# A change to a kernel

A Trainium2 kernel in raw Bass. Each change is traced through the code before it is run; then its result is given, and at the end why.

## The inputs

From the reference program:

~~~python
kernel_name = 'mk_gnn_preln_d4_gnn_r8_034a32'
~~~

The reference program's inputs, by name, type and shape:

~~~text
x: float32 [6250, 128]
src: int32 [100000]
dst: int32 [100000]
edge_attr_64: float32 [100000, 64]
edge_weight: float32 [100000]
edge_weight1: float32 [100000, 1]
L0_gnn_Wf1: float32 [1, 64]
L0_gnn_bf1: float32 [64]
L0_gnn_Wf2: float32 [64, 64]
L0_gnn_bf2: float32 [64]
L0_gnn_Wi1: float32 [128, 128]
L0_gnn_bi1: float32 [128]
L0_gnn_Wi2: float32 [128, 128]
L0_gnn_bi2: float32 [128]
L0_gnn_gamma: float32 [128]
L0_gnn_beta: float32 [128]
L0_gnn_mov_mean: float32 [128]
L0_gnn_mov_var: float32 [128]
L1_gnn_W: float32 [2, 128, 128]
L1_gnn_att_src: float32 [2, 128]
L1_gnn_att_dst: float32 [2, 128]
L1_gnn_bias: float32 [2, 128]
L1_gnn_gamma: float32 [2, 128]
L1_gnn_beta: float32 [2, 128]
L2_gnn_global_state: float32 [64]
L2_gnn_Wm1: float32 [128, 256]
L2_gnn_bm1: float32 [128]
L2_gnn_Wm2: float32 [128, 128]
L2_gnn_bm2: float32 [128]
L2_gnn_Wu1: float32 [128, 320]
L2_gnn_bu1: float32 [128]
L2_gnn_Wu2: float32 [128, 128]
L2_gnn_bu2: float32 [128]
L2_gnn_ln_g: float32 [128]
L2_gnn_ln_b: float32 [128]
L3_gnn_W: float32 [128, 128]
L3_gnn_att_src: float32 [8, 16]
L3_gnn_att_dst: float32 [8, 16]
L3_gnn_bias: float32 [128]
~~~

## The kernel

This version passes the check below. Parts that the changes do not touch are left out, as marked.

~~~python
from contextlib import ExitStack, contextmanager
import concourse.bass as bass
from concourse import mybir
F32 = mybir.dt.float32
I32 = mybir.dt.int32
BF16 = mybir.dt.bfloat16
ALU = mybir.AluOpType
ACT = mybir.ActivationFunctionType
AX = mybir.AxisListType
P = 128
N = 6250
E = 100000
# ... lines 13 to 19 left out
NBP = GN * NG
FULL = N // P
REST = N - FULL * P
EP, EC = 125, 800
G = 8
MAX_TILES = (E + NODE_TILES * (P - 1)) // P
NT = -(-MAX_TILES // (2 * G)) * 2 * G
ITERS = NT // (2 * G)
SLOTS = NT * P
NTP = NT + G
DEEP = 4
# ... lines 31 to 35 left out
RW = 72
R_DLOC, R_SRC, R_POS, R_W, R_SLOC = 64, 65, 66, 67, 68
# ... lines 38 to 45 left out
class Steps:
    def __init__(self, eng, sem, start=0):
        self.eng, self.sem, self.start, self.n = eng, sem, start, 0
    def then(self, ins):
        ins.then_inc(self.sem, 1)
        self.n += 1
        self.eng.wait_ge(self.sem, self.start + self.n)
def later(i):
    return not (isinstance(i, int) and i == 0)
def looped(eng, n, body):
    body(0, True)
    with eng.Fori(1, n) as i:
        body(i, False)
def gnn(nc, a, out):
    ctx = ExitStack()
    names = [0]
    def sem(name):
        names[0] += 1
        return nc.alloc_semaphore(name=f"{name}_{names[0]}")
    @contextmanager
    def stage_of_work():
        before = nc.snapshot_sems()
# ... lines 68 to 77 left out
    oh_d = dram("onehots", [NT // G, P, G * P])
    turned_d = dram("onehots_turned", [NT // G, P, G * P], BF16)
    tab_d = [dram(f"node_table{i}", [NBP * P, w]) for i, w in enumerate((D + 1, D + 1, D, D + 8))]
    with ctx:
# ... lines 82 to 84 left out
        iota_row = sb("iota_row", [P, P])
# ... lines 86 to 88 left out
        src_ix = sb("src_ix", [P, NT + DEEP * G], I32)
# ... lines 90 to 95 left out
        XI = sb("XI", [P, NBP, D])
# ... lines 97 to 151 left out
        def setup():
            arenas = [[t[:, :, :].rearrange("p b f -> p (b f)"), 0] for t in (Y, XI, H)]
# ... lines 154 to 206 left out
            with stage_of_work():
                attr_in, meta_in, scattered = ([sem(f"{n}{h}") for h in range(2)] for n in ("attr_in", "meta_in", "scattered"))
                tick, cleared, root_asked, root_done, chunk_ready, chunk_steps, x_in, msgs_padded = (
                    sem(n) for n in ("tick", "cleared", "root_asked", "root_done", "chunk_ready", "chunk_steps", "x_in",
                                     "msgs_padded"))
                attr_v = a["edge_attr_64"].rearrange("(p c) w -> p c w", c=EC)
                nodes_in = sem("nodes_in")
                consts, pads, edges_in, weights_in, filled, steps_v, steps_p = (
                    sem("consts"), sem("pads"), sem("edges_in"), sem("weights_in"), sem("filled"),
                    sem("steps_v"), sem("steps_p"))
                loop_a, loop_b, loop_c, counts_ready, offs_in_psum = (
                    sem(n) for n in ("loop_a", "loop_b", "loop_c", "counts_ready", "offs_in_psum"))
                filt_ready, cos_ready, upto_ready, upto_turned, reached_ready, tiles_counted = (
                    sem(n) for n in ("filt_ready", "cos_ready", "upto_ready", "upto_turned", "reached_ready", "tiles_counted"))
                tanh_ready, tanh_used = ([sem(f"{n}{h}") for h in range(2)] for n in ("tanh_ready", "tanh_used"))
                masked_s, slots_s, heads_in, att_ready, filter_taken = (
                    sem(n) for n in ("masked_s", "slots_s", "heads_in", "att_ready", "filter_taken"))
                wT_ready, wT_copied, cvec_ready, steps_a = sem("wT_ready"), sem("wT_copied"), sem("cvec_ready"), sem("steps_a")
                x_zero, bnv, bns = sem("x_zero"), sem("bnv"), sem("bns")
                NW = len(vec) + len(mat) + 7 + 9
                with nc.Block() as block:
                    @block.sync
                    def _(sp):
# ... lines 230 to 232 left out
                        sp.dma_start(wf1, a["L0_gnn_Wf1"].to_broadcast([P, NF])).then_inc(edges_in, 16)
                        sp.dma_start(bf1, a["L0_gnn_bf1"].unsqueeze(0).to_broadcast([P, NF])).then_inc(edges_in, 16)
                        sp.dma_start(bf2, a["L0_gnn_bf2"].unsqueeze(0).to_broadcast([P, NF])).then_inc(edges_in, 16)
                        sp.dma_start(wf2, a["L0_gnn_Wf2"].unsqueeze(0).to_broadcast([P, NF, NF])).then_inc(edges_in, 16)
                        for t, v in vec.values():
                            sp.dma_start(t[:, :], v.unsqueeze(0).to_broadcast([P, D])).then_inc(weights_in, 16)
# ... lines 239 to 253 left out
                        sp.dma_start(rec_d.rearrange("(k p j) w -> p k (j w)", p=P, j=G),
                                     pad_rec[:, :].unsqueeze(1).to_broadcast([P, NT // G, G * RW])).then_inc(filled, 16)
                        msg_v = msg_d.rearrange("(k p j) w -> p k (j w)", p=P, j=G)
                        scatter_rounds = EC // (2 * SC)
                        part = NT // G // scatter_rounds
                        left = NT // G - part * scatter_rounds
                        def pad_messages(k, n):
                            sp.dma_start(msg_v[:, bass.ds(k, n), :],
                                         pad_msg.unsqueeze(1).to_broadcast([P, n, G * MW])).then_inc(msgs_padded, 16)
                        def body(i, first):
                            if not first:
                                pad_messages(i * part, part)
                            for h in range(2):
                                if not first:
                                    sp.wait_ge(scattered[h], i * (16 * SC))
                                sp.dma_start(rec[h][:, :, 0:EA],
                                             attr_v[:, bass.ds((2 * i + h) * SC, SC), :]).then_inc(attr_in[h], 16)
                        looped(sp, scatter_rounds, body)
# ... lines 272 to 276 left out
                    def _(pool):
                        st = Steps(pool, steps_p)
                        st.then(pool.memset(ident[:, :], 0.0))
                        st.then(pool.affine_select(out=ident[:, :], in_=ident[:, :], compare_op=ALU.not_equal, fill=1.0,
                                                   base=0, pattern=[[-1, P]], channel_multiplier=1))
                        st.then(pool.tensor_copy(ident_b[:, :], ident[:, :]))
                        st.then(pool.memset(tri[:, :], 1.0))
                        st.then(pool.affine_select(out=tri[:, :], in_=tri[:, :], compare_op=ALU.is_gt, fill=0.0,
                                                   base=0, pattern=[[1, P]], channel_multiplier=-1))
                        st.then(pool.memset(ones[:, :], 1.0))
                        st.then(pool.memset(src_ix[:, NT:NT + DEEP * G], 0))
                        st.then(pool.iota(iota_row[:, :], [[1, P]], base=0, channel_multiplier=0,
                                          allow_small_or_imprecise_dtypes=True))
                        st.then(pool.iota(iota_t[:, :], [[1, NTP]], base=0, channel_multiplier=0,
                                          allow_small_or_imprecise_dtypes=True))
                        st.then(pool.memset(zero1[:, :], 0.0))
                        pool.sem_inc(consts, 1)
                        pr = pad_rec[:, :].rearrange("p (j w) -> p j w", w=RW)
                        pm = pad_msg[:, :].rearrange("p (j w) -> p j w", w=MW)
                        st.then(pool.memset(pad_rec[:, :], 0.0))
                        st.then(pool.memset(pad_msg[:, :], 0.0))
# ... lines 298 to 303 stand in the diff
                        pool.sem_inc(x_zero, 1)
                        c = D // 8
                        st.then(pool.memset(head_of[:, :], 1.0))
                        st.then(pool.affine_select(out=head_of[:, :], in_=head_of[:, :], compare_op=ALU.is_ge, fill=0.0,
                                                   base=0, pattern=[[-c, 8]], channel_multiplier=1))
                        st.then(pool.affine_select(out=head_of[:, :], in_=head_of[:, :], compare_op=ALU.is_ge, fill=0.0,
                                                   base=c - 1, pattern=[[c, 8]], channel_multiplier=-1))
                        pool.sem_inc(heads_in, 1)
                        def body(i, first):
                            for h in range(2):
                                pool.wait_ge(loop_b, i * 12 + 8)
                                nc.gpsimd.tensor_tensor(cums[h][:, 1, :], cums[h][:, 1, :], eqs[h][:, 1, :], ALU.mult).then_inc(masked_s, 1)
                                pool.wait_ge(masked_s, i * 2 + h + 1)
                                if not (first and h == 0):
                                    pool.wait_ge(slots_s, i * 2 + h)
                                nc.gpsimd.tensor_tensor(pos[1][:, 0:CH], pos[1][:, 0:CH], cums[h][:, 1, :], ALU.add) \
                                    .then_inc(slots_s, 1)
                        looped(pool, NB2 // 2, body)
                        pool.wait_ge(filled, 16)
                        with pool.Fori(0, EC // (2 * SC)) as i:
                            for h in range(2):
# ... lines 325 to 328 left out
                                for j in range(SC):
                                    pool.indirect_dma_start(rec_d, bass.IndirectOffsetOnAxis(ap=ixs[h][:, j:j + 1], axis=0),
# ... lines 331 to 334 left out
                    def _(pe):
                        pe.wait_ge(consts, 1)
                        def body(i, first, last=False):
                            for h in range(2):
                                pe.wait_ge(tanh_ready[h], i * 2 + 2)
                                for q in range(2):
                                    ins = nc.tensor.matmul(bank[6 + q][0:EP, 0:EC // 2], diag[h][0:EP, 0:EP],
                                                           th[h][:, q * (EC // 2):(q + 1) * (EC // 2)],
                                                           start=first and h == 0, stop=last and h == 1)
                                ins.then_inc(tanh_used[h], 1)
# ... lines 345 to 349 left out
                        body(0, True)
                        with pe.Fori(1, NF // 2 - 1) as i:
                            body(i, False)
                        body(NF // 2 - 1, False, True)
# ... lines 354 to 380 left out
                    def _(act):
                        st = Steps(act, steps_a)
                        act.wait_ge(filt_ready, 1)
                        def body(i, first):
                            for h in range(2):
                                if not first:
                                    act.wait_ge(tanh_used[h], i)
                                f = i * 2 + h
                                nc.scalar.activation(diag[h], ident[:, :], ACT.Copy, scale=wf2_sum[:, bass.ds(f, 1)]) \
                                    .then_inc(tanh_ready[h], 1)
                                nc.scalar.activation(th[h], wt, ACT.Tanh, bias=fbias[0:EP, bass.ds(f, 1)],
                                                     scale=fscale[0:EP, bass.ds(f, 1)]).then_inc(tanh_ready[h], 1)
                        looped(act, NF // 2, body)
                        st.then(nc.scalar.activation(cosine, cosine, ACT.Sin, bias=half_pi[0:EP, :], scale=-PI / CUTOFF))
# ... lines 395 to 400 left out
                        st.then(nc.scalar.copy(gs_b, gs_col[:, 0:1].to_broadcast([64, D])))
# ... lines 402 to 406 left out
                        def rounds(lo, hi):
                            def body(i, first):
                                for h in range(2):
                                    if first:
                                        act.wait_ge(cleared, 2)
                                    else:
                                        act.wait_ge(scattered[h], i * (16 * SC))
                                    nc.scalar.copy(rec[h][:, :, EA:EA + 5], meta[:, bass.ds((2 * i + h) * SC, SC), :]) \
                                        .then_inc(meta_in[h], 1)
                                    nc.scalar.copy(ixs[h], row[0][:, bass.ds((2 * i + h) * SC, SC)]).then_inc(meta_in[h], 1)
                            if lo == 0:
                                body(0, True)
                            with act.Fori(max(lo, 1), hi) as i:
                                body(i, False)
# ... lines 421 to 427 left out
                        st.then(nc.scalar.activation(bn_scale[:, :], bn_scale[:, :], ACT.Sqrt, bias=zero1[:, :]))
# ... lines 429 to 432 left out
                        nc.scalar.activation(var[:, :], var[:, :], ACT.Sqrt, bias=zero1[:, :]).then_inc(root_done, 1)
                        rounds(CHUNKS * CR - 2, CHUNKS * CR)
                    @block.vector
                    def _(dve):
                        v = nc.vector
                        st = Steps(dve, steps_v)
                        for h in range(2):
                            v.memset(rec[h][:, :, EA:RW], 0.0).then_inc(cleared, 1)
                        dve.wait_ge(nodes_in, 32)
                        dve.wait_ge(consts, 1)
                        for q in range(2):
# ... lines 444 to 446 left out
                            st.then(v.tensor_copy(meta[:, :, 4 * q:4 * q + 1], row[q][:, :].unsqueeze(2)))
                        st.then(v.tensor_copy(meta[:, :, 1:2], node[1].unsqueeze(2)))
                        def count_round(i, first):
                            for h in range(2):
                                for q in range(2):
                                    if not first:
                                        dve.wait_ge(loop_a, i * 4 + 2 * h + q - 3)
                                    b = i * 2 + h
                                    v.tensor_scalar(equal[2 * h + q], key[q], iota_row[0:EP, bass.ds(b, 1)], 0.0,
                                                    ALU.is_equal, ALU.add, accum_out=count[q][:, bass.ds(b, 1)]).then_inc(loop_a, 1)
                        looped(dve, NB2 // 2, count_round)
# ... lines 458 to 478 left out
                        def slot_round(i, c, count, base, helped):
                            at = bass.ds(c * CH, CH)
                            mine = slice(0, 1 if helped else 2)
                            def step(n, work):
                                for h in range(2):
                                    work(h, eqs[h], cums[h], bass.ds(i * 2 + h, 1))
                                dve.wait_ge(count, base + n)
                            def equal_to(h, eq, cum, b):
                                if helped and later(i):
                                    dve.wait_ge(slots_s, i * 2 + h - 1)
                                v.tensor_scalar(eq, keys[:, :, at], iota_row[0:EP, b], None, ALU.is_equal).then_inc(count, 1)
# ... lines 490 to 497 left out
                            def gather_slots(h, eq, cum, b):
                                v.tensor_tensor(slots[:, mine, at], slots[:, mine, at], cum[:, mine, :], ALU.add) \
                                    .then_inc(count, 1)
                                dve.wait_ge(count, base + 11 + h)
                            step(2, equal_to)
                            step(6, running_count)
                            step(8, carry_on)
                            step(10, mask)
                            step(12, gather_slots)
                        def slot_rows(c, then):
                            at = bass.ds(c * CH, CH)
# ... lines 509 to 516 left out
                            then(v.tensor_scalar(meta[:, at, 2:3], row[1][:, at].unsqueeze(2), 0.0, None, ALU.add))
# ... lines 518 to 520 left out
                        looped(dve, NB2 // 2 // unroll,
                               lambda i, first: [slot_round(i * unroll + k, 0, loop_b, (i * unroll + k) * 12, True)
# ... lines 523 to 529 left out
                        for q in range(2):
                            at = slice(q * (EC // 2), (q + 1) * (EC // 2))
                            st.then(v.scalar_tensor_tensor(meta[:, at, 3:4], bank[6 + q][0:EP, 0:EC // 2].unsqueeze(2),
# ... lines 533 to 586 left out
        class Dense:
            def __init__(self, work, roots=0, on_pool=None):
                steps, pool_steps, pool_done, asked, done = (
                    sem(n) for n in ("dense_steps", "pool_steps", "pool_done", "asked", "done"))
                self.pool_done, self.asked, self.done, self.n = pool_done, asked, done, 0
                with nc.Block() as block:
# ... lines 593 to 602 left out
                    def _(act):
                        for n in range(roots):
                            act.wait_ge(asked, n + 1)
                            nc.scalar.activation(var[:, :], var[:, :], ACT.Sqrt, bias=zero1[:, :]).then_inc(done, 1)
# ... lines 607 to 624 left out
        def node_product(srcs, ws, after, before=None, normed=None, cols=D, w2=None, bias=None, store=None,
                         behind=None):
            k = len(srcs)
            norm_done, ready, turned, turned_sb, in_hid, hid_ready, prod, taken, steps, stored = (
                sem(n) for n in ("norm_done", "ready", "turned", "turned_sb", "in_hid", "hid_ready", "prod", "taken", "steps", "stored"))
            turns = 2 if k == 1 else 1
            with nc.Block() as block:
# ... lines 632 to 662 left out
                def _(pe):
# ... lines 664 to 675 left out
                    def first(g):
# ... lines 677 to 683 left out
                    def last(g):
# ... lines 685 to 700 left out
                    for g in range(NG):
                        if w2 is not None:
                            first(g)
                        if g + 1 < NG:
                            turn(g + 1)
                        last(g)
                @block.scalar
                def _(act):
# ... lines 709 to 722 left out
                    for g in range(NG):
                        if normed and g + 2 < NG:
                            normed(g + 2).then_inc(norm_done, 1)
                        if w2 is not None:
# ... lines 727 to 729 left out
                            nc.scalar.activation(hid[:, :], bank[2][:, :], ACT.Relu, bias=bias[:, 0:1]).then_inc(hid_ready, 1)
                        if g + 1 < NG:
                            copy(g + 1)
        def softplus_product(src, w1, bias, w2, before, after):
            flat = [t[:, :, :].rearrange("p b f -> p (b f)") for t in (XI, Y)]
            words = GN * P
            ready, turned, turned_sb, in_hid, z_out, absolute, exps, logs, halves, prod, taken, steps = (
                sem(n) for n in ("ready", "turned", "turned_sb", "in_hid", "z_out", "absolute", "exps", "logs", "halves",
# ... lines 738 to 740 left out
            with nc.Block() as block:
                @block.vector
                def _(dve):
# ... lines 744 to 749 left out
                    for g in range(NG):
# ... lines 751 to 753 left out
                        v.tensor_scalar(flat[0][:, g * words:(g + 1) * words], bank[2 + g % 2][:, :], bias[:, 0:1], None,
# ... lines 755 to 792 left out
                def _(act):
# ... lines 794 to 799 left out
                    for g in range(NG):
# ... lines 801 to 804 left out
                        nc.scalar.activation(flat[1][:, g * words:(g + 1) * words], bank[2 + g % 2][:, :], ACT.Abs,
                                             bias=bias[:, 0:1]).then_inc(absolute, 1)
                    act.wait_ge(absolute, NG)
                    for n in range(2):
                        nc.scalar.activation(flat[1][:, half[n]], flat[1][:, half[n]], ACT.Exp, bias=zero1[:, :], scale=-1.0) \
                            .then_inc(exps, 1)
                    for n in range(2):
                        act.wait_ge(exps, n + 1)
                        nc.scalar.activation(flat[1][:, half[n]], flat[1][:, half[n]], ACT.Ln, bias=one1[:, :]).then_inc(logs, 1)
        one1 = sb("one1", [P, 1])
        HALVES = ROUNDS * DEEP
        Yflat = Y[:, :, :].rearrange("p b f -> p (b f)")
        oh = [Yflat[:, q * G * P:(q + 1) * G * P] for q in range(DEEP)]
        ohT = [oh[2 + h] for h in range(2)]
        ixr = [sb(f"ixr{q}", [P, G], I32) for q in range(DEEP)]
        ring = rows + [Yflat[:, 4 * G * P + h * G * AW:4 * G * P + (h + 1) * G * AW].rearrange("p (j w) -> p j w", j=G)
                       for h in range(DEEP - 2)]
        z = [sb(f"z{h}", [P, G, 8]) for h in range(2)]
        adc = sb("adc", [P, NBP * 48], BF16)
        turned_buf = sb("turned_buf", [P, DEEP * G * P // 2])
        words = G * P // 2
        ohbT = [turned_buf[:, q * words:(q + 1) * words].bitcast(BF16) for q in range(DEEP)]
        attrT = [turned_buf[0:EA, h * G * P:(h + 1) * G * P] for h in range(2)]
        pk = sb("pk", [P, G, 16])
        poolt, spt = sem("pool_tick"), sem("sync_tick")
# ... lines 830 to 838 stand in the diff
                tiles[0:1, bass.ds(n * G, G)], engines=[engine], min_val=0,
                max_val=(NODE_TILES - 1) * (AW if tiles is not tile_of_d else 1),
                skip_runtime_bounds_check_because="setup cuts them at NODE_TILES - 1")[1]
        def known(n, least):
            return not isinstance(n, int) or n >= least
        class Places:
            def __init__(self, sets, per_bank):
                self.sets, self.per_bank, self.banks = sets, per_bank, -(-G // per_bank)
            def at(self, q, j, w):
                b = 8 - self.sets * self.banks + q % self.sets * self.banks + j // self.per_bank
                return bank[b][:, j % self.per_bank * AW:j % self.per_bank * AW + w]
        two_sets, one_set = Places(2, 3), Places(1, 2)
        def sum_tiles(pe, n, q, places, onehots, messages, w, added):
            if known(n, places.sets):
                pe.wait_ge(added, (n - places.sets + 1) * G)
            for j in range(G):
                ins = nc.tensor.matmul(places.at(q, j, w), tiles_of_half(onehots)[:, j, :], messages[:, j, 0:w],
                                       start=True, stop=True)
            return ins
        def add_sums(dve, n, q, places, tiles, w, summed, signals, added):
            at = node_tiles(mybir.EngineType.DVE, tiles, n)
            dve.wait_ge(summed, signals)
            for j in range(G):
                acc = sums[j % 2][:, bass.ds(at[j], w)]
                if j >= 2 or known(n, 1):
                    dve.wait_ge(added, n * G + j - 1)
                nc.vector.tensor_tensor(acc, acc, places.at(q, j, w), ALU.add).then_inc(added, 1)
        def ahead(h):
            return (1, 0) if h == 0 else (0, 1)
        def layer0_dst_pass():
            rec_in, scaled, sent, kept, oh_out, turned_out = (
# ... lines 870 to 877 stand in the diff
                def _(sp):
                    def keep_onehots(i, h):
                        sp.wait_ge(oh_ready, 2 * i + h + 1)
                        sp.sem_inc(spt, 1)
                        sp.dma_start(oh_d[bass.ds(2 * i + h, 1)].rearrange("k p w -> (k p) w"), oh[h]) \
                            .then_inc(oh_out[h], 16)
                        sp.wait_ge(narrowed, 4 * i + 2 * h + 2)
                        sp.sem_inc(spt, 1)
                        sp.dma_start(turned_d[bass.ds(2 * i + h, 1)].rearrange("k p w -> (k p) w"), ohbT[h]) \
                            .then_inc(turned_out[h], 16)
                    def body(i, first):
                        for h in range(2):
                            if not first:
                                sp.wait_ge(kept[h], i)
                                sp.sem_inc(spt, 1)
                            sp.dma_start(recs[h][:, :, :].rearrange("p j w -> p (j w)"),
                                         rec_v[bass.ds(2 * i + h, 1)].rearrange("k p w -> (k p) w")).then_inc(rec_in[h], 16)
                            if h:
                                keep_onehots(i, 0)
                            elif not first:
                                keep_onehots(i - 1, 1)
                    looped(sp, ITERS, body)
                    keep_onehots(ITERS - 1, 1)
                    for h in range(2):
                        sp.wait_ge(oh_out[h], 16 * ITERS)
                        sp.wait_ge(turned_out[h], 16 * ITERS)
                @block.vector
                def _(dve):
                    def prepare(i, h):
# ... lines 907 to 917 stand in the diff
                            dve.wait_ge(sent[h], i * (16 * G))
                        nc.vector.tensor_copy(rows[h][:, :, D:D + 1], fields[:, bass.ds(t, G), R_SLOC - EA:R_SLOC - EA + 1]) \
                            .then_inc(scaled[h], 1)
                        nc.vector.tensor_copy(ixr[h][:, :].unsqueeze(2),
                                              fields[:, bass.ds(t, G), R_POS - EA:R_POS - EA + 1]) \
                            .then_inc(scaled[h], 1)
                        dve.wait_ge(pe_done, i * 2 + h + 2)
                        for n in range(2):
                            nc.vector.tensor_tensor(rows[h][:, 4 * n:4 * n + 4, 0:D],
                                                    bank[2 + n][:, :].rearrange("p (j f) -> p j f", f=D),
                                                    fields[:, bass.ds(t + 4 * n, 4), R_W - EA:R_W - EA + 1].to_broadcast([P, 4, D]),
                                                    ALU.mult).then_inc(scaled[h], 1)
                        dve.wait_ge(scaled[h], i * 4 + 4)
# ... lines 931 to 937 stand in the diff
                        for h in range(2):
                            nh, step = ahead(h)
                            if not (last and h == 1):
                                prepare(i + step, nh)
                            finish(i, h)
                    body(0, False)
                    with dve.Fori(1, ITERS - 1) as i:
                        body(i, False)
                    body(ITERS - 1, True)
                    for n in range(2):
                        dve.wait_ge(kept[n], ITERS)
                    nc.vector.tensor_copy(src_ix[:, 0:NT].unsqueeze(2), fields[:, :, 1:2])
                    nc.vector.tensor_tensor(X[:, :, :], X[:, :, :], per_col(bn_shift), ALU.add)
                @block.tensor
                def _(pe):
                    def turn(i, h):
                        pe.wait_ge(oh_ready, 2 * i + h + 1)
                        if later(i) or h:
                            pe.wait_ge(narrowed, i * 4 + 2 * h)
                        for j in range(G):
                            ins = nc.tensor.transpose(bank[j // 4][:, (j % 4) * P:(j % 4) * P + P],
                                                      tiles_of_half(oh[h])[:, j, :], ident[:, :])
                        return ins
                    def pick(i, h):
                        at = node_tiles(mybir.EngineType.PE, tile_of_d, 2 * i + h)
                        if later(i) or h:
                            pe.wait_ge(psum_free, i * 2 + h)
                        for j in range(G):
                            if j % 4 == 0:
                                pe.wait_ge(ohT_ready, i * 4 + 2 * h + j // 4 + 1)
                            ins = nc.tensor.matmul(bank[2 + j // 4][:, (j % 4) * P:(j % 4) * P + P],
                                                   ohT[h][:, j * P:j * P + P], Hflat[:, bass.ds(at[j] * AW, D)],
                                                   start=True, stop=True)
                        ins.then_inc(pe_done, 1)
                    turn(0, 0).then_inc(pe_done, 1)
                    def body(i, last):
                        for h in range(2):
                            nh, step = ahead(h)
                            if not (last and h == 1):
                                turn(i + step, nh)
                            pick(i, h)
                    body(0, False)
                    with pe.Fori(1, ITERS - 1) as i:
                        body(i, False)
                    body(ITERS - 1, True)
# ... lines 983 to 988 stand in the diff
                        act.wait_ge(pe_done, i * 2 + h + 1)
                        for n in range(2):
# ... lines 991 to 997 stand in the diff
                        for h in range(2):
                            pool.wait_ge(scaled[h], i * 4 + 4)
                            pool.sem_inc(poolt, 1)
                            for j in range(G):
                                pool.indirect_dma_start(
                                    msg_d, bass.IndirectOffsetOnAxis(ap=ixr[h][:, j:j + 1], axis=0),
                                    rows[h][:, j, 0:MW], None, bounds_check=SLOTS - 1, oob_is_err=False).then_inc(sent[h], 16)
                    for h in range(2):
                        pool.wait_ge(sent[h], 16 * G * ITERS)
        def layer0_src_pass():
            deep, oh_deep = 8, 4
            msg_in, apart, distance, oh_ready = ([sem(f"{n}{q}") for q in range(deep)] for n in
                                                 ("msg_in", "apart", "distance", "oh_ready"))
            summed, added, odd_cleared = sem("summed"), sem("added"), sem("odd_cleared")
            msg_v = msg_d.rearrange("(k p j) w -> k p (j w)", p=P, j=G)
            places = [XI[:, :, :].rearrange("p b f -> p (b f)"), edge_buf[:, :]]
            sent_msgs = [t[:, q * G * MW:(q + 1) * G * MW] for t in places for q in range(t.shape[1] // (G * MW))][0:deep]
            by_tile = [m.rearrange("p (j w) -> p j w", w=MW) for m in sent_msgs]
            onehots = [oh[q % oh_deep] for q in range(deep)]
            rounds = HALVES // deep
            with nc.Block() as block:
                @block.sync
                def _(sp):
                    def body(i, first):
                        for q in range(deep):
                            n = i * deep + q
                            if not first:
                                sp.wait_ge(summed, n - deep + 1)
                                sp.sem_inc(spt, 1)
                            sp.dma_start(sent_msgs[q], msg_v[bass.ds(n, 1)].rearrange("k p w -> (k p) w")) \
                                .then_inc(msg_in[q], 16)
                    looped(sp, rounds, body)
                @block.gpsimd
                def _(pool):
                    def body(i, first):
                        for q in range(deep):
                            n = i * deep + q
                            if known(n, oh_deep):
                                pool.wait_ge(summed, n - oh_deep + 1)
                                pool.sem_inc(poolt, 1)
                            pool.wait_ge(msg_in[q], i * 16 + 16)
                            pool.sem_inc(poolt, 1)
                            nc.gpsimd.tensor_tensor(tiles_of_half(onehots[q]), iota_row[:, :].unsqueeze(1).to_broadcast([P, G, P]),
                                                    by_tile[q][:, :, D:D + 1].to_broadcast([P, G, P]), ALU.subtract) \
                                .then_inc(apart[q], 1)
                    looped(pool, rounds, body)
                @block.scalar
                def _(act):
                    def body(i, first):
                        for q in range(deep):
                            act.wait_ge(apart[q], i + 1)
                            nc.scalar.activation(onehots[q], onehots[q], ACT.Abs, bias=zero1[:, :]).then_inc(distance[q], 1)
                            act.wait_ge(distance[q], i + 1)
                            nc.scalar.activation(onehots[q], onehots[q], ACT.Relu, bias=one1[:, :], scale=-1.0) \
                                .then_inc(oh_ready[q], 1)
                    looped(act, rounds, body)
                @block.vector
                def _(dve):
                    nc.vector.memset(H[:, :, :], 0.0).then_inc(odd_cleared, 1)
                    dve.wait_ge(odd_cleared, 1)
                    looped(dve, rounds, lambda i, first: [
# ... lines 1059 to 1061 left out
                def _(pe):
                    def body(i, first):
                        for q in range(deep):
                            n = i * deep + q
                            pe.wait_ge(oh_ready[q], i + 1)
                            sum_tiles(pe, n, q, two_sets, onehots[q], by_tile[q], D, added).then_inc(summed, 1)
                    looped(pe, rounds, body)
        def copy_index(r, q, ix_ready):
            nc.scalar.copy(ixr[q][:, :], src_ix[:, bass.ds((r * DEEP + q) * G, G)]).then_inc(ix_ready[q], 1)
        def gather_rows(pool, r, q, first, table, w, summed, signals, ix_ready, rows_in):
            if not first:
# ... lines 1073 to 1076 left out
            for j in range(G):
                pool.indirect_dma_start(ring[q][:, j, 0:w], None, table,
                                        bass.IndirectOffsetOnAxis(ap=ixr[q][:, j:j + 1], axis=0)).then_inc(rows_in[q], 16)
# ... lines 1080 to 1083 left out
        def each_half(eng, body):
            for q in range(DEEP):
                body(0, q, q)
            with eng.Fori(1, ROUNDS - 1) as r:
                for q in range(DEEP):
                    body(r, q, r * DEEP + q)
            for q in range(DEEP):
                body(ROUNDS - 1, q, (ROUNDS - 1) * DEEP + q)
        def exists(n):
            return not isinstance(n, int) or n < HALVES
        def gat_pass(table, heads, meanwhile):
# ... lines 1095 to 1100 left out
            maxed, reduced, asked, exped, parts_ready, sums_cleared = (
                sem(n) for n in ("maxed", "reduced", "asked", "exped", "parts_ready", "sums_cleared"))
            def bounds_and_parts(dve, v, then):
# ... lines 1104 to 1109 left out
                then(v.tensor_tensor(bound, ad, gmax_all[:, 0:heads].unsqueeze(1).to_broadcast([P, NBP, heads]), ALU.add))
# ... lines 1111 to 1121 left out
            rows_in, ix_ready, oh_in, turned_in = ([sem(f"{n}{q}") for q in range(DEEP)] for n in
                                                   ("rows_in", "ix_ready", "oh_in", "turned_in"))
            pe_done, logits, probs, msg_ready, zst, added, node_steps = (
                sem(n) for n in ("pe_done", "logits", "probs", "msg_ready", "zst", "added", "node_steps"))
            with nc.Block() as block:
                @block.sync
                def _(sp):
                    def load(r, q, n):
                        if isinstance(n, int) and n == 2:
                            sp.wait_ge(parts_ready, 1)
                        if known(n, DEEP):
                            sp.wait_ge(pe_done, n - DEEP + 1)
                            sp.sem_inc(spt, 1)
                        sp.dma_start(ohbT[q], turned_d[bass.ds(n, 1)].rearrange("k p w -> (k p) w")).then_inc(turned_in[q], 16)
                        if known(n, DEEP):
                            sp.wait_ge(pe_done, n - DEEP + 2)
                            sp.sem_inc(spt, 1)
                        sp.dma_start(oh[q], oh_d[bass.ds(n, 1)].rearrange("k p w -> (k p) w")).then_inc(oh_in[q], 16)
                    each_half(sp, load)
                @block.gpsimd
                def _(pool):
                    pool.wait_ge(maxed, 1)
                    pool.partition_all_reduce(gmax_all[:, 0:heads], gmax[:, 0:heads], P, bass.bass_isa.ReduceOp.max) \
                        .then_inc(reduced, 1)
                    looped(pool, ROUNDS, lambda r, first: [gather_rows(pool, r, q, first, table, w, pe_done, 2, ix_ready, rows_in)
                                                           for q in range(DEEP)])
                @block.vector
                def _(dve):
# ... lines 1150 to 1154 left out
                    def half(r, q, n):
                        dve.wait_ge(rows_in[q], r * (16 * G) + 16 * G)
                        if not known(n, 1):
                            dve.wait_ge(pe_done, 1)
# ... lines 1159 to 1169 left out
                        if known(n, 1):
                            add_sums(dve, n - 1, q - 1, two_sets, acc_of_d, w, pe_done, n + 1, added)
                        if heads > 1:
                            dve.wait_ge(probs, n + 1)
                            split = "p j (k c) -> p j k c"
                            nc.vector.tensor_tensor(ring[q][:, :, 0:D].rearrange(split, c=c),
                                                    ring[q][:, :, 0:D].rearrange(split, c=c),
                                                    ring[q][:, :, D:w].unsqueeze(3).to_broadcast([P, G, heads, c]),
                                                    ALU.mult).then_inc(msg_ready, 1)
                    each_half(dve, half)
                    add_sums(dve, HALVES - 1, DEEP - 1, two_sets, acc_of_d, w, pe_done, HALVES + 1, added)
                @block.scalar
                def _(act):
                    for q in range(DEEP):
                        copy_index(0, q, ix_ready)
                    nc.scalar.copy(ACC[:, :, :], zero1[:, :].unsqueeze(2).to_broadcast([P, NBP, AW])).then_inc(sums_cleared, 1)
                    act.wait_ge(asked, 1)
                    nc.scalar.activation(ps_self, ps_self, ACT.Exp, bias=zero1[:, :]).then_inc(exped, 1)
                    def half(r, q, n):
                        act.wait_ge(logits, n + 1)
                        nc.scalar.activation(ring[q][:, :, D:w], z[q % 2][:, :, 0:heads], ACT.Exp, bias=zero1[:, :]) \
                            .then_inc(probs, 1)
                        if heads == 1:
                            act.wait_ge(probs, n + 1)
                            for j in range(G):
                                ins = nc.scalar.activation(ring[q][:, j, 0:D], ring[q][:, j, 0:D], ACT.Copy,
                                                           scale=ring[q][:, j, D:D + 1])
# ... lines 1197 to 1200 left out
                def _(pe):
                    def pick(r, q, n):
                        at = node_tiles(mybir.EngineType.PE, tile_of_d, n)
                        pe.wait_ge(turned_in[q], r * 16 + 16)
                        for j in range(G):
                            ins = nc.tensor.matmul(picks(q)[:, j * 6 * heads:(j + 1) * 6 * heads],
                                                   ohbT[q][:, j * P:j * P + P], adc[:, bass.ds(at[j] * (6 * heads), 6 * heads)],
# ... lines 1208 to 1211 left out
                    pick(0, 1, 1).then_inc(pe_done, 1)
                    def half(r, q, n):
# ... lines 1214 to 1218 left out
                        sum_tiles(pe, n, q, two_sets, oh[q], ring[q], w, added).then_inc(pe_done, 1)
                    each_half(pe, half)
        def mlp_pass(table, meanwhile):
            w = D + 1
            rows_in, ix_ready, ones_in, oh_in = ([sem(f"{n}{q}") for q in range(DEEP)] for n in
                                                 ("rows_in", "ix_ready", "ones_in", "oh_in"))
            rec_in = [sem(f"rec_in{h}") for h in range(2)]
            pe_tick, node_steps = sem("pe_tick"), sem("node_steps")
            first_turn, edge_done, at_ready, added_rows, hid_ready, summed, added = (
                sem(n) for n in ("first_turn", "edge_done", "at_ready", "added_rows", "hid_ready", "summed", "added"))
            rec_v = rec_d.rearrange("(k p j) w -> k p (j w)", p=P, j=G)
            with nc.Block() as block:
# ... lines 1231 to 1235 left out
                def _(sp):
                    def load(r, q, n):
# ... lines 1238 to 1241 left out
                        sp.dma_start(recs[h][:, :, :].rearrange("p j w -> p (j w)"),
                                     rec_v[bass.ds(n, 1)].rearrange("k p w -> (k p) w")).then_inc(rec_in[h], 16)
# ... lines 1244 to 1246 left out
                        sp.dma_start(oh[q], oh_d[bass.ds(n, 1)].rearrange("k p w -> (k p) w")).then_inc(oh_in[q], 16)
# ... lines 1248 to 1287 left out
                def _(pe):
# ... lines 1289 to 1312 left out
                    def half(r, q, n):
# ... lines 1314 to 1319 left out
                        sum_tiles(pe, n, q, one_set, oh[q], ring[q], w, added).then_inc(summed, 1)
                    each_half(pe, half)
        def gat_product(l, heads, table, addends, normed, before=None):
# ... lines 1323 to 1354 left out
        def norm_into_x(t, gamma):
            norm_done, steps, asked, done = (sem(n) for n in ("norm_done", "steps", "asked", "done"))
            with nc.Block() as block:
                @block.scalar
                def _(act):
# ... lines 1360 to 1362 left out
                    nc.scalar.activation(var[:, :], var[:, :], ACT.Sqrt, bias=zero1[:, :]).then_inc(done, 1)
# ... lines 1364 to 1397 left out
        for l in range(2):
            with stage_of_work():
# ... lines 1400 to 1406 left out
                weights_in_den = sem("weights_in_den")
# ... lines 1408 to 1468 left out
        with stage_of_work():
            gat_product(2, 8, tab_d[3], [(X, vec["L3_gnn_bias"][0])], relu_norm_x)
            gat_pass(tab_d[3], 8, lambda v, then: self_loops(v, then, 8))
            den_ready, written, steps, pool_steps = (sem(n) for n in ("den_ready", "written", "steps", "pool_steps"))
            parts = [slice(n * GN * 3, (n + 1) * GN * 3) for n in range(3)] + [slice(GN * 9, NBP)]
            part_ready = [sem(f"part_ready{n}") for n in range(4)]
# ... lines 1475 to 1516 left out
~~~

## The check

Each version is built for the chip and then run in the instruction-level simulator with its race detector on. The run must end, and the outputs must be finite and agree with the reference within bounds. A version can fail by a data race, a semaphore race, a deadlock, NaN or inf, wrong values, a read of memory that it has not written, or a refusal by the build. The simulator fills memory that was never written with NaN and refuses most reads of bytes that still belong to an earlier tile.

## Change 1, to the kernel above

~~~diff
--- before.py
+++ after.py
@@ -298,6 +298,8 @@
                         st.then(pool.memset(pr[:, :, R_DLOC:R_DLOC + 1], -1.0))
                         st.then(pool.memset(pr[:, :, R_SLOC:R_SLOC + 1], -1.0))
                         st.then(pool.memset(pr[:, :, R_POS:R_POS + 1], float(SKIP)))
+                        st.then(pool.iota(pr[:, :, R_SRC:R_SRC + 1], [[1, G], [1, 1]], base=0, channel_multiplier=G,
+                                          allow_small_or_imprecise_dtypes=True))
                         st.then(pool.memset(pm[:, :, D:D + 1], -1.0))
                         pool.sem_inc(pads, 1)
                         st.then(pool.memset(X[:, :, :], 0.0))
@@ -830,9 +832,6 @@
         Hflat = H[:, :, :].rearrange("p b w -> p (b w)")
         def tiles_of_half(t):
             return t.rearrange("p (j n) -> p j n", j=G)
-        def onehot(h, loc):
-            return nc.vector.tensor_tensor(tiles_of_half(oh[h]), iota_row[:, :].unsqueeze(1).to_broadcast([P, G, P]),
-                                           loc.to_broadcast([P, G, P]), ALU.is_equal)
         sums = [ACC[:, :, :].rearrange("p b w -> p (b w)"), Hflat]
         def node_tiles(engine, tiles, n):
             return nc.values_load_multi_w_load_instructions(
@@ -870,8 +869,9 @@
                 [sem(f"{n}{h}") for h in range(2)] for n in ("rec_in", "scaled", "sent", "kept", "oh_out", "turned_out"))
             oh_ready, pe_done, ohT_ready, narrowed, psum_free = (
                 sem(n) for n in ("oh_ready", "pe_done", "ohT_ready", "narrowed", "psum_free"))
-            cleared = sem("cleared")
-            fields = XI[:, :, :].rearrange("p b f -> p (b f)")[:, 0:NT * 5].rearrange("p (t k) -> p t k", k=5)
+            cleared, ones_set, distance = sem("cleared"), sem("ones_set"), sem("distance")
+            dlocs = XI[:, :, :].rearrange("p b f -> p (b f)")[:, 0:NT * 5]
+            fields = dlocs.rearrange("p (t k) -> p t k", k=5)
             rec_v = rec_d.rearrange("(k p j) w -> k p (j w)", p=P, j=G)
             with nc.Block() as block:
                 @block.sync
@@ -907,11 +907,6 @@
                         t = i * 2 * G + h * G
                         dve.wait_ge(rec_in[h], i * 16 + 16)
                         nc.vector.tensor_copy(fields[:, bass.ds(t, G), :], recs[h][:, :, EA:EA + 5]).then_inc(kept[h], 1)
-                        dve.wait_ge(kept[h], i + 1)
-                        if later(i):
-                            dve.wait_ge(pe_done, i * 2 + h - 1)
-                            dve.wait_ge(oh_out[h], i * 16)
-                        onehot(h, fields[:, bass.ds(t, G), 0:1]).then_inc(oh_ready, 1)
                     def finish(i, h):
                         t = i * 2 * G + h * G
                         if later(i):
@@ -931,7 +926,7 @@
                         dve.sem_inc(psum_free, 1)
                     for h in range(2):
                         nc.vector.memset(rows[h][:, :, D:D + 8], 0.0).then_inc(cleared, 1)
-                    nc.vector.memset(one1[:, :], 1.0)
+                    nc.vector.memset(one1[:, :], 1.0).then_inc(ones_set, 1)
                     dve.wait_ge(cleared, 2)
                     prepare(0, 0)
                     def body(i, last):
@@ -983,6 +978,17 @@
                 @block.scalar
                 def _(act):
                     nc.scalar.copy(ACC[:, :, :], zero1[:, :].unsqueeze(2).to_broadcast([P, NBP, AW]))
+                    def make_onehot(i, h):
+                        act.wait_ge(kept[h], i + 1)
+                        if later(i):
+                            act.wait_ge(pe_done, i * 2 + h - 1)
+                            act.wait_ge(oh_out[h], i * 16)
+                        for j in range(G):
+                            ins = nc.scalar.activation(oh[h][:, j * P:j * P + P], iota_row[:, :], ACT.Abs, scale=-1.0,
+                                                       bias=dlocs[:, bass.ds(((i * 2 + h) * G + j) * 5, 1)])
+                        ins.then_inc(distance, 1)
+                        act.wait_ge(distance, i * 2 + h + 1)
+                        nc.scalar.activation(oh[h], oh[h], ACT.Relu, bias=one1[:, :], scale=-1.0).then_inc(oh_ready, 1)
                     def copy_turned(i, h):
                         if later(i):
                             act.wait_ge(turned_out[h], i * 16)
@@ -991,7 +997,18 @@
                             at = slice(n * 512, n * 512 + 512)
                             nc.scalar.copy(ohT[h][:, at], bank[n][:, :]).then_inc(ohT_ready, 1)
                             nc.scalar.copy(ohbT[h][:, at], bank[n][:, :]).then_inc(narrowed, 1)
-                    looped(act, ITERS, lambda i, first: [copy_turned(i, h) for h in range(2)])
+                    act.wait_ge(ones_set, 1)
+                    make_onehot(0, 0)
+                    def body(i, last):
+                        for h in range(2):
+                            nh, step = ahead(h)
+                            if not (last and h == 1):
+                                make_onehot(i + step, nh)
+                            copy_turned(i, h)
+                    body(0, False)
+                    with act.Fori(1, ITERS - 1) as i:
+                        body(i, False)
+                    body(ITERS - 1, True)
                 @block.gpsimd
                 def _(pool):
                     with pool.Fori(0, ITERS) as i:
~~~

### Trace

1. The diff, in order.
 - Setup, Pool: a new `pool.iota` into `pr[:, :, R_SRC:R_SRC + 1]`, column 65 of `pad_rec`.
 - The helper `onehot`, a vector `is_equal`, is deleted.
 - New semaphores `ones_set` and `distance`, and a flat view `dlocs` of the same `XI` words as `fields`.
 - `prepare` loses the waits on `kept[h]`, `pe_done` and `oh_out[h]`, and the one-hot that raised `oh_ready`.
 - The `one1` memset now increments `ones_set`.
 - The scalar engine gains `make_onehot`, which writes `oh[h]` by Abs and Relu, and a peeled loop that runs it one half ahead of `copy_turned`.

2. Is the iota legal, and are its values safe? The output is [P, G, 1], with pattern `[[1, G], [1, 1]]` and multiplier 8, so the values are 8p + j, from 0 to 1023. They are fp32, like `iota_row`. The memset of `pad_rec` precedes it through `st.then`, and `pool.sem_inc(pads, 1)` follows it. Rows up to 1023 lie under N = 6250. Padding keeps `R_DLOC` at -1, so its one-hot row is zero and a finite gathered row adds nothing. How the tables fill those rows is in left-out lines, but they are numbers of real nodes. Nothing fails in the printed part.

3. Is the one-hot arithmetic right? `dlocs[:, bass.ds(((i * 2 + h) * G + j) * 5, 1)]` is field 0 of tile t + j, which is `R_DLOC`. Abs gives |dloc - column|, and Relu with scale -1 and bias 1 gives max(0, 1 - distance). For integers this is exactly 1 at equality and 0 elsewhere; dloc = -1 gives distances of 1 and more, hence all zeros. The bias is a [P, 1] pointer operand, which the Trainium skill's ScalarE page allows. Relu with `bias=one1` is covered by `act.wait_ge(ones_set, 1)`.

4. Does the scalar engine order Abs before Relu? The eighth Abs of each half increments `distance`. Half (0,0) waits for 1, (0,1) for 2, (1,0) for 3, and (i,h) for 2i + h + 1. The queue is strict FIFO, and the increment sits on the last Abs, so the count matches.

5. Is `oh[h]` free when rewritten? For (1,0) the waits are `pe_done` at 1 and `oh_out[0]` at 16. `pe_done` = 1 is `turn(0,0)`, which read `oh[0]`. For (1,1), `pe_done` = 2 is `pick(0,0)`, issued after `turn(0,1)`. For a middle (i,0), 2i - 1 is `pick(i-2,1)`, after `turn(i-1,0)`. The moved waits protect both readers.

6. Can the new scalar order deadlock? The scalar engine runs (0,0), (0,1), `copy_turned(0,0)`, then `make_onehot(1,0)`, `copy_turned(0,1)`.
 - `make_onehot(1,0)` needs `kept[0]` at 2, from `prepare(1,0)`, which comes after `finish(0,0)` on the vector engine.
 - `finish(0,0)` needs `pe_done` at 2, from `pick(0,0)`, which needs `ohT_ready` from `copy_turned(0,0)`. That one was issued earlier.
 - `oh_out[0]` at 16 needs `keep_onehots(0,0)`, which waits for `oh_ready` at 1.
 - The second record load needs `narrowed` at 2, again from `copy_turned(0,0)`.
 The last trip skips `make_onehot` for h = 1, as the tensor and vector engines skip theirs. The chain advances.

7. What went with the removed vector block? `dve.wait_ge(kept[h], i + 1)` stood after the copy into `fields` and ordered it for every later vector instruction, not only for the one-hot. Who reads `fields` later on the vector engine? `finish` does, first through `nc.vector.tensor_copy(rows[h][:, :, D:D + 1], fields[:, bass.ds(t, G), R_SLOC - EA:R_SLOC - EA + 1])`, then through the copy of `R_POS` into `ixr[h]`, both before its wait on `pe_done`.

8. Does some other wait restore that order in a middle trip? Take `finish(i,1)`. `finish(i,0)` before it waited for `pe_done` at 2i + 2, which is `pick(i,0)`. The tensor engine issues `turn(i,1)` first, which waited for `oh_ready` at 2i + 2, and the scalar engine raised that only after `kept[1]` reached i + 1. So `prepare(i,1)` is ordered. For `finish(i,0)` with i at least 1, `finish(i-1,1)` waited for `pe_done` at 2i + 1, hence `turn(i,0)`, hence `kept[0]` at i + 1. The last trip closes the same way, and the tail has its own wait on `kept[n]`.

9. And in the first trip? The vector stream is: wait `cleared` at 2; wait `rec_in[0]` at 16; copy tiles 0 to 7 into `fields`, `kept[0]` = 1; wait `rec_in[1]` at 16; copy tiles 8 to 15, `kept[1]` = 1; then `finish(0,0)`. Since `later(0)` is false, the wait on `sent` is absent. Its first instruction reads `fields` tiles 0 to 7, field `R_SLOC`. Could `rec_in[1]` imply `kept[0]`? The sync body with `first` true issues both record loads without waiting for `kept`, so it does not. `pe_done` at 2 is awaited only after both copies. No semaphore wait lies between the write and the two reads.

10. Does queue order suffice here? The Trainium skill's VectorE page says that the drain between operations does not make a same-engine read after write safe, and that the back end treats one as needing a semaphore. It also reports that one intervening vector operation removed the stale read on silicon, and `prepare(0,1)` is one. That is a measured timing effect, not a semaphore order a race detector can follow. The kernel itself takes no credit for distance: `dve.wait_ge(loop_a, i * 4 + 2 * h + q - 3)` waits for a vector write four instructions back before rewriting `equal`, and `add_sums` waits across an intervening add on the other accumulator. So these reads are unordered accesses to `XI`.

11. Remaining places. `fields` written by the vector engine and read by the scalar engine is covered by `act.wait_ge(kept[h], i + 1)`. The tensor engine and the DMA read `oh` behind `oh_ready`. The initial copy into `ACC` shares no bytes with the one-hots. Two more semaphores are a small growth.

12. Weighing: values, progress and operand rules hold in every place tested. One pair is left open on every schedule: `prepare(0,0)` writing `fields` tiles 0 to 7, and the first two copies of `finish(0,0)` reading them, after the removal of the only wait between them. The forecast is a data race reported on `XI` in the first trip of the destination pass. The residual doubt is whether the detector lets in-order vector instructions with one operation between them pass.

Verdict before the run: it fails with a data race (chance of passing: 17 in 100).

### Result

The version failed with a data race.

~~~text
RaceCondition: Single-core race (core 0)
READ(XI_12) without proper synchronization with prior op WRITE(XI_12) which is DVE instruction #1843, but this READ is only synchronized with DVE instructions through #1841.
Prior Instruction I-1966 : DVE TensorCopy wait:S[rec_in0_127]>=16 out=[dt.float32@XI_12_set:[[6656, 128], [1, 40]]] in=[dt.float32@edge_buf_14_set+2240:[[3328, 128], [72, 8], [1, 5]]]  update:S[kept0_133]++1
Current Instruction I-1969 : DVE TensorCopy out=[dt.float32@edge_buf_14_set+128:[[3328, 128], [136, 8]]] in=[dt.float32@XI_12_set+4:[[6656, 128], [5, 8]]]  update:S[scaled0_129]++1
~~~

## Trying a fix

Step 9 found it: I-1966, `prepare(0, 0)`, writes `XI_12` with `kept0_133`; I-1969, the `R_SLOC` copy, reads it, synchronized only through #1841, not #1843. A repair can wait on `kept[h]` at i + 1. Before that copy, one wait also covers the `R_POS` and `R_W` reads.

~~~diff
--- before.py
+++ after.py
@@ -912,4 +912,5 @@
                         if later(i):
                             dve.wait_ge(sent[h], i * (16 * G))
+                        dve.wait_ge(kept[h], i + 1)
                         nc.vector.tensor_copy(rows[h][:, :, D:D + 1], fields[:, bass.ds(t, G), R_SLOC - EA:R_SLOC - EA + 1]) \
                             .then_inc(scaled[h], 1)
~~~

At `finish(i, h)` exactly i + 1 copies for that half have been issued, each raising `kept[h]` by one, so the wait covers the needed write and is always reachable. The next increment follows the wait in program order, so no semaphore race arises. No space is added. The remaining risk is a later fault hidden by the first, in the new scalar order or the padding rows, but their counts and values hold as traced. Chance of passing: 90 in 100.

The patched version passed the check.

The run confirms that one wait before the `R_SLOC` copy satisfies the check; the patched version was not run on a chip. The patch cures the fault by a real order and keeps the whole change. From the second trip on, other waits already imply that order, as step 8 shows. It gives up only the freedom of `finish(i, h)` to start reading before `kept[h]` arrives. The wait could also stand in `prepare`, after the copy into `fields`.

## Why change 1 failed

The deciding rule is the checker's: issue order on the vector engine orders no read after a write. The Trainium skill's VectorE page agrees that such a read needs a semaphore. Before the change, the wait on `kept[h]` in `prepare` protected these reads; `make_onehot` took it to the scalar queue. On a chip, that page measured one intervening vector operation removing the stale read, so likely only the checker objects; not run, and no guarantee.

The trace in hindsight. The forecast was right. Step 7 decided it by asking what else the removed wait ordered; steps 8 and 9 narrowed the gap to the first trip, and the message names the first of the two reads listed there.

Step 6 has one false line: "The second record load needs `narrowed` at 2". The second load issued is (0,1), before `keep_onehots(0, 0)`; the load that follows that wait is the third, for (1,0). The deadlock argument stands. Step 9 is also false where it says that no semaphore wait lies between the write and the reads, and step 12 where it calls the removed wait the only one between them: the wait on `rec_in[1]` stands there too. As step 9 shows, it orders nothing against the write, so the forecast stands.

Step 2 rested on left-out lines for the gathered rows. The result settles step 12's doubt: the detector does not pass in-order vector instructions with one between. The patched version's pass also bears out, in the simulator, the iota, the one-hot arithmetic and the freedom from deadlock.

To carry over. When work moves to another engine and takes its semaphore wait along, check which later instructions on the old engine relied on that wait, above all in the first trip, where waits guarded by `later(i)` are absent.
